# Two-layer block: banded attention, expert FFN, selective scan, gated FFN

A Trainium2 kernel in raw Bass, and a series of changes to it. Each change is traced through the code, then its result is given.

Five engine programs in one `nc.Block()` set up weights and then run `Fori(0, B)`, one batch element per trip, each gated by `batch_end`. Ordering is by semaphores whose counts run on across batches, so waits are written with indices such as `v = b * TILES + i`. `CREDIT` gives some semaphores a starting count, which gpsimd adds before its first `batch_end` increment. In the attention loop the tensor engine writes scores to PSUM banks 0 to 3 and weighted values to bank 4, the scalar engine takes exponentials into `pt`, and the vector engine normalises bank 4 into `att`. In the state loop the tensor engine broadcasts rows into banks 0 to 3 and accumulates into banks 4 to 7, the scalar engine writes `bs` and `dA`, gpsimd writes `dBu`, and the vector engine scans and writes `hc`.

## The inputs

The reference program's inputs, by name, type and shape:

~~~text
L0_attn_x: float32 [4, 1024, 128]
L0_attn_Wqkv: float32 [128, 384]
L0_attn_bqkv: float32 [384]
L0_attn_Wout: float32 [128, 128]
L0_attn_bout: float32 [128]
L0_ffn_wqkv: float32 [24, 128]
L0_ffn_w1: float32 [8, 704, 128]
L0_ffn_w2: float32 [8, 128, 352]
L1_attn_W_in: float32 [128, 512]
L1_attn_conv_k: float32 [4, 128, 256]
L1_attn_conv_b: float32 [256]
L1_attn_W_x: float32 [256, 96]
L1_attn_W_dt: float32 [64, 256]
L1_attn_b_dt: float32 [256]
L1_attn_A_log: float32 [256, 16]
L1_attn_D: float32 [256]
L1_attn_W_out: float32 [256, 128]
L1_ffn_w_gate: float32 [352, 128]
L1_ffn_w_up: float32 [352, 128]
L1_ffn_w_down: float32 [128, 352]
~~~

## The kernel

This version passes the check below. Parts that the changes do not touch are left out, as marked.

~~~python
from contextlib import ExitStack
import numpy as np
import concourse.bass as bass
from concourse import mybir
F32 = mybir.dt.float32
BF16 = mybir.dt.bfloat16
I32 = mybir.dt.int32
U32 = mybir.dt.uint32
ALU = mybir.AluOpType
ACT = mybir.ActivationFunctionType
AX = mybir.AxisListType
P = 128
B, N = 4, 1024
TILES = N // P
HALF = N // 2
HEADS, DH = 16, 8
BAND = 64
NPAD = N + 2 * BAND
SETS = 2
HPS = HEADS // SETS
EXPERTS, F = 8, 352
CH = [(0, 128), (128, 128), (256, 96)]
DI, NST, DTR, TAPS = 256, 16, 64, 4
BLK = 16
NEG = -1.0e30
R_VALID = 9 * DH
R_MAX = R_VALID + 1
K_QK = R_VALID + 1
K_ALL = R_MAX + 3
FULL = 1024
def program(nc, x, Wqkv, bqkv, Wout, bout, wr, w1, w2, W_in, conv_k, conv_b, W_x, W_dt, b_dt, A_log, Dp, W_out,
            w_gate, w_up, w_down, out):
    parts_d = nc.dram_tensor("parts_d", [2, 3, P, N], BF16, kind="Internal").ap()
    rows_d = nc.dram_tensor("rows_d", [2, HPS * NPAD], BF16, kind="Internal").ap()
    maxp_d = nc.dram_tensor("maxp_d", [3, HEADS, N], BF16, kind="Internal").ap()
    with ExitStack() as ctx:
        def sb(name, shape, dt=F32, where=ctx):
            return where.enter_context(nc.sbuf_tensor(name, shape, dt))
        def sem(name):
            return ctx.enter_context(nc.semaphore(name))
# ... lines 41 to 47 left out
        wdt_in = sb("wdt_in", [P, 2, DTR])
        wbc_in = sb("wbc_in", [P, 2, 3, 2 * NST])
        wdt_s = sb("wdt_s", [DTR, DI])
        wo2_s = sb("wo2_s", [P, 2, P])
        wguT = sb("wguT", [P, 2 * F])
        wdT = sb("wdT", [P, 3, P])
        sel = sb("sel", [96, 2 * NST, P], BF16)
        ident = sb("ident", [P, P])
        identb = sb("identb", [P, P], BF16)
# ... lines 57 to 64 left out
        D_s = sb("D_s", [P, 2])
        A_s = sb("A_s", [P, 2, NST])
        iota8 = sb("iota8", [P, EXPERTS])
        eps_s = sb("eps_s", [P, 1])
# ... lines 69 to 133 left out
        with ExitStack() as stg:
            st1 = [sb(f"st1_{i}", [P, 6, P], F32, stg) for i in range(2)]
            st2 = [sb(f"st2_{i}", [P, F], F32, stg) for i in range(2)]
            stg_s = sb("stg_s", [P, 6, P], F32, stg)
            std_s = sb("std_s", [P, F], F32, stg)
            wr_s = sb("wr_s", [3 * EXPERTS, P], F32, stg)
            tw = sb("tw", [P, 6 * P], F32, stg)
            am_w = sb("am_w", [P, 48], F32, stg)
            ri_w = sb("ri_w", [P, 48], F32, stg)
            al_s = sb("al_s", [P, 2, NST], F32, stg)
            rows = sb("rows", [1, HPS * NPAD], BF16, stg)
            ones_row = sb("ones_row", [1, HPS * NPAD], BF16, stg)
        ps = ctx.enter_context(nc.psum_tensor("ps", [P, 8, 512], F32))
        def bank(i, n=1):
            return ps[:, i:i + n, :].rearrange("p a b -> p (a b)")
        S = {}
        def sg_(name):
            if name not in S:
                S[name] = sem(name)
            return S[name]
        for name in ("w_in", "cst", "st_free", "st_tr", "st_cp", "q_w", "q_wc", "wg_t", "wg_c", "a_neg", "pad", "rowset",
                     "settled", "rowdma", "rowout", "stz", "x_in", "ln", "ln_c", "std_r", "xn_r", "xnT_p", "xnT_r", "qk_p", "full_r", "v_p", "v_r", "rt_p", "rt_r",
                     "hi_r", "rest1_r", "mid_r", "lo_r", "part_out", "stack_in", "rexp_i", "rexp_o", "rout", "two_i", "two_o",
                     "score_r", "ag_p", "sa_r", "h_r", "o_p", "o_r", "s1_p", "max_r", "nmT_p", "nmT_r", "mp_r", "mp_out", "mp_in",
                     "s2_p", "p_r", "pv_p", "den_r", "att_r", "attT_p", "attT_r", "wo_p", "x1_r",
                     "in_p", "in_r", "conv_p", "u_r", "dbc_p", "dbc_r", "bcp_r", "bch", "dt_p", "z_r", "sp_r", "dl_r", "du_r",
                     "bb_p", "bb_r", "cc_p", "dA_r", "dBu_r", "h_s", "hc_r", "y_p", "y_r", "yg_r",
                     "ffx", "xq_r", "xqT_p", "xqT_r", "gu_p", "sg_r", "hb_r", "ffh", "hq_r", "hqT_p", "hqT_r",
                     "dn_p", "res_r", "o_out", "batch_end"):
            sg_(name)
        S["st_in"] = [sem("st_in0"), sem("st_in1")]
        block = ctx.enter_context(nc.Block())
        def settle(eng):
            eng.sem_inc(S["settled"], 1)
        def quantise(dve, chain, v, t, am, ri, scale_nb):
            n = scale_nb
            v3 = v.rearrange("p (n k) -> p n k", k=BLK)
            t3 = t.rearrange("p (n k) -> p n k", k=BLK)
# ... lines 172 to 182 left out
        def _(sp):
            ctx.enter_context(nc.allow_non_contiguous_dma(reason="biases and per-channel constants, a few KB"))
            W = []
            for dst, src in (
# ... lines 187 to 194 left out
                (wr_s[:, :], wr),
                (stg_s[:, 0:2, :], w_gate[0:256, :].rearrange("(c p) d -> p c d", p=P)),
                (stg_s[0:96, 2, :], w_gate[256:F, :]),
                (stg_s[:, 3:5, :], w_up[0:256, :].rearrange("(c p) d -> p c d", p=P)),
                (stg_s[0:96, 5, :], w_up[256:F, :]),
                (std_s[:, :], w_down),
            ) + tuple((wbc_in[:, :, r, :], W_x[:, DTR:].rearrange("(h p) c -> p h c", p=P)) for r in range(3)):
                sp.dma_start(dst, src).then_inc(S["w_in"], 16)
                W.append(1)
            assert len(W) == N_W
            for e in range(EXPERTS):
                if e >= 2:
                    sp.wait_ge(S["st_tr"], 9 * (e - 1))
                d = st1[e % 2]
                sp.dma_start(d[:, 0:2, :], w1[e, 0:256, :].rearrange("(c p) d -> p c d", p=P)).then_inc(S["st_in"][e % 2], 16)
                sp.dma_start(d[0:96, 2, :], w1[e, 256:F, :]).then_inc(S["st_in"][e % 2], 16)
                sp.dma_start(d[:, 3:5, :], w1[e, F:F + 256, :].rearrange("(c p) d -> p c d", p=P)).then_inc(S["st_in"][e % 2], 16)
                sp.dma_start(d[0:96, 5, :], w1[e, F + 256:2 * F, :]).then_inc(S["st_in"][e % 2], 16)
                sp.dma_start(st2[e % 2][:, :], w2[e]).then_inc(S["st_in"][e % 2], 16)
            sp.wait_ge(S["st_cp"], 3 * EXPERTS)
            sp.wait_ge(S["wg_c"], 3)
            sp.wait_ge(S["rowset"], 3)
            sp.wait_ge(S["a_neg"], 2)
            sp.dma_start(rows_d[0:1, :], rows[:, :]).then_inc(S["rowout"], 16)
            sp.dma_start(rows_d[1:2, :], ones_row[:, :]).then_inc(S["rowout"], 16)
            sp.wait_ge(S["rowout"], 32)
            sp.sem_inc(S["batch_end"], 1)
            with sp.Fori(0, B) as b:
                sp.wait_ge(S["batch_end"], 5 * b + 5)
                sp.dma_start(x_b[:, :, :], x[bass.ds(b, 1), :, :].rearrange("o (i p) d -> p (o i) d", p=P)).then_inc(S["x_in"], 16)
                sp.wait_ge(S["pad"], b * SETS + SETS)
                for s in range(SETS):
                    sp.dma_start(qs[s][R_VALID:R_VALID + 1, :, :], rows_d[1:2, 0:HPS * N].rearrange("o (h t) -> o h t", h=HPS)).then_inc(S["rowdma"], 16)
# ... lines 228 to 244 left out
                sp.wait_ge(S["mp_r"], b * 3 + 3)
                sp.dma_start(maxp_d.rearrange("j h n -> h j n"), mpart[:, :, :]).then_inc(S["mp_out"], 16)
                sp.wait_ge(S["mp_out"], b * 16 + 16)
                for s in range(SETS):
                    sp.dma_start(qs[s][R_MAX:R_MAX + 3, :, :], maxp_d[:, s * HPS:(s + 1) * HPS, :]).then_inc(S["mp_in"], 16)
                sp.wait_ge(S["res_r"], b * TILES + TILES)
                sp.dma_start(out[bass.ds(b, 1), :, :].rearrange("o (i p) d -> p (o i) d", p=P), res[:, :, :]).then_inc(S["o_out"], 16)
                sp.wait_ge(S["o_out"], b * 16 + 16)
                sp.sem_inc(S["batch_end"], 1)
        @block.gpsimd
        def _(pool):
            n = 0
            def c(ins):
                nonlocal n
                n += 1
                ins.then_inc(S["cst"], 1)
                pool.wait_ge(S["cst"], n)
            c(pool.memset(ident[:, :], 0.0))
            c(pool.affine_select(out=ident[:, :], in_=ident[:, :], compare_op=ALU.not_equal, fill=1.0, base=0,
                                 pattern=[[-1, P]], channel_multiplier=1))
            c(pool.tensor_copy(identb[:, :], ident[:, :]))
            c(pool.memset(mask_q[:, :], 0.0))
            c(pool.affine_select(out=mask_q[:, :], in_=mask_q[:, :], compare_op=ALU.is_ge, fill=NEG, base=0,
                                 pattern=[[1, 2 * P]], channel_multiplier=-1))
            c(pool.affine_select(out=mask_q[:, :], in_=mask_q[:, :], compare_op=ALU.is_ge, fill=NEG, base=2 * BAND,
                                 pattern=[[-1, 2 * P]], channel_multiplier=1))
            c(pool.memset(mask_k[:, :], 0.0))
            c(pool.affine_select(out=mask_k[:, 0:P], in_=mask_k[:, 0:P], compare_op=ALU.is_ge, fill=NEG, base=0,
                                 pattern=[[-1, P]], channel_multiplier=1))
            c(pool.affine_select(out=mask_k[:, P:2 * P], in_=mask_k[:, P:2 * P], compare_op=ALU.is_ge, fill=NEG, base=0,
                                 pattern=[[1, P]], channel_multiplier=-1))
            c(pool.memset(zerob[:, :], 0.0))
            c(pool.memset(eps_s[:, :], 1e-5))
            c(pool.memset(one_s[:, :], 1.0))
            c(pool.iota(iota8[:, :], pattern=[[1, EXPERTS]], base=0, channel_multiplier=0, allow_small_or_imprecise_dtypes=True))
            c(pool.memset(sel[:, :, :], 0.0))
            for j in range(3):
                c(pool.affine_select(out=sel[:, :, :], in_=sel[:, :, :], compare_op=ALU.not_equal, fill=1.0, base=-32 * j,
                                     pattern=[[-1, 2 * NST], [0, P]], channel_multiplier=1))
            c(pool.memset(xnT[:, :], 0.0))
            assert n == N_CST
            pool.memset(rows[:, :], 0.0).then_inc(S["rowset"], 1)
            pool.memset(ones_row[:, :], 1.0).then_inc(S["rowset"], 1)
            pool.wait_ge(S["rowset"], 2)
            r3 = rows[0:1, :].rearrange("p (h t) -> p h t", h=HPS)
            pool.memset(r3[:, :, 0:BAND], NEG)
            pool.memset(r3[:, :, BAND + N:NPAD], NEG).then_inc(S["rowset"], 1)
            for name, k in CREDIT.items():
                pool.sem_inc(S[name], k)
            pool.sem_inc(S["batch_end"], 1)
            with pool.Fori(0, B) as b:
                pool.wait_ge(S["batch_end"], 5 * b + 5)
                settle(pool)
                for s in range(SETS):
                    pool.memset(ks[s][:, :, 0:BAND], 0.0)
                    pool.memset(ks[s][:, :, BAND + N:NPAD], 0.0).then_inc(S["pad"], 1)
                for a in range(2):
                    pool.wait_ge(S["hi_r"], b * 2 + a + 1)
                    pool.tensor_tensor(rest[:, :], full[:, :], part[:, 0, :], ALU.subtract).then_inc(S["rest1_r"], 1)
                    pool.wait_ge(S["mid_r"], b * 2 + a + 1)
                    pool.tensor_tensor(part[:, 2, :], rest[:, :], part[:, 1, :], ALU.subtract).then_inc(S["lo_r"], 1)
                pool.wait_ge(S["du_r"], b * 2 + 2)
                settle(pool)
                with pool.Fori(0, NST // 2) as n2:
                    for j in range(2):
                        pool.wait_ge(S["bb_r"], b * NST + n2 * 2 + j + 1)
                        for g in range(2):
                            k = (b * NST + n2 * 2 + j) * 2 + g
                            pool.wait_ge(S["h_s"], k)
                            pool.tensor_tensor(dBu[g][:, :], du[:, g, :], bs[j][:, :], ALU.mult).then_inc(S["dBu_r"], 1)
                pool.sem_inc(S["batch_end"], 1)
        @block.scalar
        def _(act):
            act.wait_ge(S["w_in"], 16 * N_W)
            act.activation(A_s[:, :, :], al_s[:, :, :], ACT.Exp).then_inc(S["a_neg"], 1)
            for e in range(EXPERTS):
                for k, (bk, w) in enumerate(((0, F), (1, F), (2, 384))):
                    act.wait_ge(S["st_tr"], 9 * e + 3 * k + 3)
                    if k < 2:
                        act.copy(w1T[:, e, k * F:(k + 1) * F], bank(3 * (e % 2) + bk)[:, 0:w]).then_inc(S["st_cp"], 1)
                    else:
                        act.copy(w2T[:, e, 0:2, :], bank(3 * (e % 2) + bk)[:, 0:2 * P].rearrange("p (c h) -> p c h", c=2))
                        act.copy(w2T[0:96, e, 2, :], bank(3 * (e % 2) + bk)[0:96, 2 * P:3 * P]).then_inc(S["st_cp"], 1)
            act.wait_ge(S["wg_t"], 7)
            act.copy(wguT[:, :], ps[:, 6:8, 0:F]).then_inc(S["wg_c"], 1)
            act.wait_ge(S["wg_t"], 10)
            act.copy(wdT[:, 0:2, :], bank(0)[:, 0:256].rearrange("p (c h) -> p c h", c=2))
            act.copy(wdT[0:96, 2, :], bank(0)[0:96, 256:384]).then_inc(S["wg_c"], 1)
            act.copy(wrT[:, :], bank(1)[:, 0:24]).then_inc(S["wg_c"], 1)
            act.sem_inc(S["batch_end"], 1)
            with act.Fori(0, B) as b:
                act.wait_ge(S["batch_end"], 5 * b + 5)
                def layer_norm(k):
                    act.wait_ge(S["ln"], b * 2 + k + 1)
                    act.activation(std[:, :], mv[:, :, 1], ACT.Sqrt, bias=eps_s[:, :]).then_inc(S["std_r"], 1)
                    for h in range(2):
                        act.wait_ge(S["xnT_p"], b * 4 + 2 * k + h + 1)
                        act.copy(xnT[:, BAND + h * HALF:BAND + (h + 1) * HALF], bank(h)).then_inc(S["xnT_r"], 1)
# ... lines 343 to 365 left out
                with act.Fori(0, TILES) as i:
                    v = b * TILES + i
                    for g in range(4):
                        act.wait_ge(S["s2_p"], v * 4 + g + 1)
                        act.wait_ge(S["pv_p"], v * 4 + g + 1)
                        act.activation(pt[g % 2][:, :, :, :], bank(2 * (g % 2), 2), ACT.Exp, scale=float(DH) ** -0.5).then_inc(S["p_r"], 1)
                for h in range(2):
                    act.wait_ge(S["attT_p"], b * 2 + h + 1)
# ... lines 374 to 381 left out
                for g in range(2):
                    act.wait_ge(S["conv_p"], b * 2 + g + 1)
                    act.activation(u[:, g, :], bank(2 * (1 + g) + 2, 2), ACT.Silu, bias=cb_s[:, g:g + 1]).then_inc(S["u_r"], 1)
                act.wait_ge(S["dbc_p"], b * 2 + 1)
                act.copy(dtr[:, :], bank(0, 2)[0:DTR, :]).then_inc(S["dbc_r"], 1)
                act.wait_ge(S["dbc_p"], b * 2 + 2)
                act.copy(bc[:, :], bank(2, 2)[0:96, :]).then_inc(S["dbc_r"], 1)
                act.wait_ge(S["z_r"], b * 2 + 2)
                act.activation(delta[:, :, :], delta[:, :, :], ACT.Exp).then_inc(S["sp_r"], 1)
                act.wait_ge(S["sp_r"], b * 2 + 1)
                act.activation(delta[:, :, :], delta[:, :, :], ACT.Ln, bias=one_s[:, :]).then_inc(S["sp_r"], 1)
                act.wait_ge(S["dl_r"], b + 1)
                settle(act)
                with act.Fori(0, NST // 2) as n2:
                    for j in range(2):
                        v = b * NST + n2 * 2 + j
                        act.wait_ge(S["bb_p"], v + 1)
                        act.wait_ge(S["dBu_r"], v * 2 - 2 + 2)
                        act.copy(bs[j][:, :], bank(0, 2)).then_inc(S["bb_r"], 1)
                        for g in range(2):
                            act.wait_ge(S["h_s"], v * 2 + g)
                            act.activation(dA[g][:, :], delta[:, g, :], ACT.Exp,
                                           scale=A_s[:, g, bass.ds(n2 * 2 + j, 1)]).then_inc(S["dA_r"], 1)
                for i in range(TILES):
                    act.wait_ge(S["xqT_p"], b * TILES + i + 1)
                    act.copy(xqT[i % 2][:, :], bank(i % 2)[:, 0:P]).then_inc(S["xqT_r"], 1)
                    act.wait_ge(S["gu_p"], b * TILES + i + 1)
                    act.activation(sg[i % 2][:, :], bank(2 + 2 * (i % 2))[:, 0:F], ACT.Silu).then_inc(S["sg_r"], 1)
                for i in range(TILES):
                    act.wait_ge(S["hqT_p"], b * TILES + i + 1)
                    act.copy(hqT[i % 2][:, 0:2, :], bank(i % 2)[:, 0:2 * P].rearrange("p (c t) -> p c t", c=2))
                    act.copy(hqT[i % 2][0:96, 2, :], bank(i % 2)[0:96, 2 * P:3 * P]).then_inc(S["hqT_r"], 1)
                act.sem_inc(S["batch_end"], 1)
        @block.tensor
        def _(pe):
            pe.wait_ge(S["cst"], N_CST)
            for e in range(EXPERTS):
                pe.wait_ge(S["st_in"][e % 2], 16 * 5 * (e // 2 + 1))
                if e >= 2:
                    pe.wait_ge(S["st_cp"], 3 * (e - 1))
                for k in range(2):
                    for c, (f0, m) in enumerate(CH):
                        pe.transpose(bank(3 * (e % 2) + k)[:, f0:f0 + m], st1[e % 2][0:m, 3 * k + c, :], ident[0:m, 0:m]).then_inc(S["st_tr"], 1)
                for c, (f0, m) in enumerate(CH):
                    pe.transpose(bank(3 * (e % 2) + 2)[0:m, c * P:(c + 1) * P], st2[e % 2][:, f0:f0 + m], ident[:, :]).then_inc(S["st_tr"], 1)
            pe.wait_ge(S["q_w"], 18)
            for k in range(2):
                for c, (f0, m) in enumerate(CH):
                    pe.transpose(bank(6 + k)[:, f0:f0 + m], stg_s[0:m, 3 * k + c, :], ident[0:m, 0:m]).then_inc(S["wg_t"], 1)
            pe.wait_ge(S["st_cp"], 3 * EXPERTS)
            pe.transpose(bank(1)[:, 0:24], wr_s[:, :], ident[0:24, 0:24]).then_inc(S["wg_t"], 1)
            for c, (f0, m) in enumerate(CH):
                pe.transpose(bank(0)[0:m, c * P:(c + 1) * P], std_s[:, f0:f0 + m], ident[:, :]).then_inc(S["wg_t"], 1)
            pe.wait_ge(S["wg_c"], 3)
            pe.sem_inc(S["batch_end"], 1)
            with pe.Fori(0, B) as b:
                pe.wait_ge(S["batch_end"], 5 * b + 5)
                def layer_norm(k):
                    pe.wait_ge(S["xn_r"], b * 2 + k + 1)
                    for h in range(2):
                        for i in range(4):
                            t = pe.transpose(bank(h)[:, i * P:(i + 1) * P], xn[:, 4 * h + i, :], ident[:, :])
                        t.then_inc(S["xnT_p"], 1)
                    pe.wait_ge(S["xnT_r"], b * 4 + 2 * k + 2)
# ... lines 446 to 462 left out
                with pe.Fori(0, 2) as tb:
                    v = b * 2 + tb
                    def down(e):
                        pe.wait_ge(S["h_r"], v * 24 + 3 * e + 3)
                        pe.wait_ge(S["o_r"], v * 8 + e - 1 + 2)
                        for s in range(4):
                            for c, (f0, m) in enumerate(CH):
                                t = pe.matmul(bank(6 + e % 2)[:, s * P:(s + 1) * P], hT[e % 2][0:m, c, s * P:(s + 1) * P],
                                              w2T[0:m, e, c, :], start=(c == 0), stop=(c == 2))
                        t.then_inc(S["o_p"], 1)
# ... lines 473 to 490 left out
                with pe.Fori(0, TILES) as i:
                    v = b * TILES + i
                    for g in range(4):
                        pe.wait_ge(S["max_r"], v * 4 + g - 1 + 2)
                        for hh in range(4):
                            s, h = divmod(g * 4 + hh, HPS)
# ... lines 497 to 499 left out
                        t.then_inc(S["s1_p"], 1)
                pe.wait_ge(S["max_r"], (b + 1) * TILES * 4 + 2)
                for i in range(TILES):
                    t = pe.transpose(bank(4 + i // 4)[0:HEADS, (i % 4) * P:(i % 4 + 1) * P], negmax[:, i, :], ident[:, :])
                t.then_inc(S["nmT_p"], 1)
                pe.wait_ge(S["mp_in"], (b + 1) * 32)
                pe.wait_ge(S["nmT_r"], b + 1)
                settle(pe)
                with pe.Fori(0, TILES) as i:
                    v = b * TILES + i
                    def scores(g):
                        pe.wait_ge(S["p_r"], v * 4 + g - 1 + 2)
                        for hh in range(4):
                            s, h = divmod(g * 4 + hh, HPS)
                            o = bank(2 * (g % 2) + hh // 2)[:, (hh % 2) * 256:(hh % 2) * 256 + 256]
                            q = qs[s][0:K_ALL, h, bass.ds(i * P, P)]
                            pe.matmul(o, identb[:, :], mask_k[:, :], start=True, stop=False)
                            pe.matmul(o[:, 0:P], ks[s][0:K_ALL, h, bass.ds(i * P, P)], q, start=False, stop=False)
                            t = pe.matmul(o[:, P:2 * P], ks[s][0:K_ALL, h, bass.ds(i * P + P, P)], q, start=False, stop=True)
                        t.then_inc(S["s2_p"], 1)
                    def values(g):
                        pe.wait_ge(S["p_r"], v * 4 + g + 1 + 2)
                        if g == 0:
                            pe.wait_ge(S["att_r"], v)
                        for hh in range(4):
                            hd = g * 4 + hh
                            o = bank(4)[:, hd * 9:hd * 9 + 9]
                            pe.matmul(o, pt[g % 2][:, hh, 0, :], vaug[:, bass.ds(i, 1), hd, :], start=True, stop=False)
                            t = pe.matmul(o, pt[g % 2][:, hh, 1, :], vaug[:, bass.ds(i + 1, 1), hd, :], start=False, stop=True)
                        t.then_inc(S["pv_p"], 1)
                    scores(0)
                    for g in range(1, 4):
                        scores(g)
                        values(g - 1)
                    values(3)
                pe.wait_ge(S["att_r"], (b + 1) * TILES)
                for h in range(2):
                    for i in range(4):
                        t = pe.transpose(bank(4 + h)[:, i * P:(i + 1) * P], att[:, 4 * h + i, :, :].rearrange("p h c -> p (h c)"), ident[:, :])
                    t.then_inc(S["attT_p"], 1)
                for h in range(2):
                    pe.wait_ge(S["attT_r"], b * 2 + h + 1)
                    for i in range(4 * h, 4 * h + 4):
                        t = pe.matmul(bank(6 + h)[:, (i % 4) * P:(i % 4 + 1) * P], attT[:, i * P:(i + 1) * P], wout_s[:, :], start=True, stop=True)
                    t.then_inc(S["wo_p"], 1)
                layer_norm(1)
                for g in range(4):
                    if g >= 2:
                        pe.wait_ge(S["in_r"], b * 4 + g - 1)
                    for h in range(2):
                        t = pe.matmul(bank(2 + 2 * (g % 2) + h), win_s[:, g * P:(g + 1) * P], xnT[:, BAND + h * HALF:BAND + (h + 1) * HALF],
                                      start=True, stop=True)
                    t.then_inc(S["in_p"], 1)
# ... lines 553 to 569 left out
                        t = pe.matmul(bank(2 + h)[0:96, :], wbc_in[:, g, :, :].rearrange("p r c -> p (r c)"), u[:, g, h * HALF:(h + 1) * HALF],
                                      start=(g == 0), stop=(g == 1))
                t.then_inc(S["dbc_p"], 1)
                pe.wait_ge(S["dbc_r"], b * 2 + 1)
                for g in range(2):
                    for h in range(2):
                        t = pe.matmul(bank(4 + 2 * g + h), wdt_s[:, g * P:(g + 1) * P], dtr[:, h * HALF:(h + 1) * HALF], start=True, stop=True)
                    t.then_inc(S["dt_p"], 1)
                pe.wait_ge(S["z_r"], b * 2 + 2)
                pe.wait_ge(S["bcp_r"], b + 1)
                for k in range(4):
                    pe.matmul(bank(4 + k), identb[:, :], zerob[:, :], start=True, stop=False)
                settle(pe)
                with pe.Fori(0, NST // 2) as n2:
                    for j in range(2):
                        v = b * NST + n2 * 2 + j
                        st = n2 * 2 + j
                        pe.wait_ge(S["bb_r"], v)
                        for h in range(2):
                            t = pe.matmul(bank(h), sel[:, bass.ds(st, 1), :].rearrange("p o c -> p (o c)"), bcp[:, h * HALF:(h + 1) * HALF],
                                          start=True, stop=True)
                        t.then_inc(S["bb_p"], 1)
                        pe.wait_ge(S["hc_r"], v * 2)
                        for h in range(2):
                            t = pe.matmul(bank(2 + h), sel[:, bass.ds(st + NST, 1), :].rearrange("p o c -> p (o c)"),
                                          bcp[:, h * HALF:(h + 1) * HALF], start=True, stop=True)
                        t.then_inc(S["cc_p"], 1)
                        for g in range(2):
                            pe.wait_ge(S["hc_r"], v * 2 + g + 1)
                            for h in range(2):
                                t = pe.matmul(bank(4 + 2 * g + h), ident[:, :], hc[g][:, h * HALF:(h + 1) * HALF], start=False, stop=False)
                            t.then_inc(S["y_p"], 1)
                for k in range(4):
                    t = pe.matmul(bank(4 + k), identb[:, :], zerob[:, :], start=False, stop=True)
                t.then_inc(S["y_r"], 1)
                pe.wait_ge(S["xq_r"], b + 1)
                for i in range(TILES):
                    if i >= 2:
                        pe.wait_ge(S["xqT_r"], b * TILES + i - 1)
                    pe.transpose(bank(i % 2)[:, 0:P], xq[:, i, :], ident[:, :]).then_inc(S["xqT_p"], 1)
                    pe.wait_ge(S["xqT_r"], b * TILES + i + 1)
                    if i >= 2:
                        pe.wait_ge(S["hb_r"], b * TILES + i - 1)
                    for k in range(2):
                        t = pe.matmul(bank(2 + 2 * (i % 2) + k)[:, 0:F], xqT[i % 2][:, :], wguT[:, k * F:(k + 1) * F], start=True, stop=True)
                    t.then_inc(S["gu_p"], 1)
# ... lines 616 to 635 left out
        def _(dve):
            qn = 0
            def wchain(ins):
                nonlocal qn
                qn += 1
                ins.then_inc(S["q_w"], 1)
                dve.wait_ge(S["q_w"], qn)
            for c in (2, 5):
                dve.memset(stg_s[96:P, c, :], 0.0).then_inc(S["stz"], 1)
            dve.wait_ge(S["stz"], 2)
            dve.wait_ge(S["w_in"], 16 * N_W)
            quantise(dve, wchain, stg_s[:, :, :].rearrange("p c d -> p (c d)"), tw[:, :], am_w[:, :], ri_w[:, :], 48)
            quantise(dve, wchain, std_s[:, :], tw[:, 0:F], am_w[:, 0:F // BLK], ri_w[:, 0:F // BLK], F // BLK)
            assert qn == 18
            dve.wait_ge(S["a_neg"], 1)
            dve.tensor_scalar(A_s[:, :, :], A_s[:, :, :], -1.0, None, ALU.mult).then_inc(S["a_neg"], 1)
            dve.sem_inc(S["batch_end"], 1)
            with dve.Fori(0, B) as b:
                dve.wait_ge(S["batch_end"], 5 * b + 5)
                cn = 0
                def link(ins):
                    nonlocal cn
                    cn += 1
                    ins.then_inc(S["ln_c"], 1)
                    dve.wait_ge(S["ln_c"], b * N_LINK + cn)
# ... lines 661 to 679 left out
                def split(a):
                    dve.wait_ge(S["full_r"], b * 2 + a + 1)
                    dve.tensor_copy(part[:, 0, :], full[:, :]).then_inc(S["hi_r"], 1)
                    dve.wait_ge(S["rest1_r"], b * 2 + a + 1)
                    dve.tensor_copy(part[:, 1, :], rest[:, :]).then_inc(S["mid_r"], 1)
# ... lines 685 to 731 left out
                with dve.Fori(0, 2) as tb:
                    v = b * 2 + tb
                    def gather(e):
                        dve.wait_ge(S["o_p"], v * 8 + e + 1)
                        for s in range(4):
                            xa = x_b[:, bass.ds(tb * 4 + s, 1), :].rearrange("p o d -> p (o d)")
                            if s == 0 and e:
                                dve.wait_ge(S["o_r"], v * 8 + e + 2)
                            t = dve.scalar_tensor_tensor(out=xa, in0=bank(6 + e % 2)[:, s * P:(s + 1) * P],
                                                         scalar=score[:, bass.ds(tb * 4 + s, 1), e], in1=xa, op0=ALU.mult, op1=ALU.add)
                        t.then_inc(S["o_r"], 1)
                    for e in range(EXPERTS):
                        for c, (f0, m) in enumerate(CH):
# ... lines 745 to 751 left out
                with dve.Fori(0, TILES) as i:
                    v = b * TILES + i
                    for g in range(4):
                        dve.wait_ge(S["s1_p"], v * 4 + g + 1)
                        dve.tensor_reduce(negmax[:, bass.ds(i, 1), 4 * g:4 * g + 4].rearrange("p o h -> p (o h)"),
                                          bank(2 * (g % 2), 2).rearrange("p (h k) -> p h k", h=4), AX.X, ALU.max,
                                          negate=True).then_inc(S["max_r"], 1)
                dve.wait_ge(S["nmT_r"], b + 1)
                dve.tensor_copy(mpart[:, 0, :], mT[:, :]).then_inc(S["mp_r"], 1)
# ... lines 761 to 766 left out
                with dve.Fori(0, TILES) as i:
                    v = b * TILES + i
                    dve.wait_ge(S["pv_p"], v * 4 + 4 + 2)
                    o3 = bank(4)[:, 0:HEADS * 9].rearrange("p (h c) -> p h c", h=HEADS)
                    dve.reciprocal(den[:, :], o3[:, :, DH]).then_inc(S["den_r"], 1)
                    dve.wait_ge(S["den_r"], v + 1)
                    dve.tensor_tensor(att[:, bass.ds(i, 1), :, :].rearrange("p o h c -> p (o h) c"), o3[:, :, 0:DH],
                                      den[:, :].unsqueeze(2).broadcast_to([P, HEADS, DH]), ALU.mult).then_inc(S["att_r"], 1)
                dve.wait_ge(S["o_r"], (b + 1) * 16 + 2)
                for h in range(2):
                    dve.wait_ge(S["wo_p"], b * 2 + h + 1)
# ... lines 778 to 788 left out
                link(dve.tensor_copy(bch[:, :], bcr[:, :]))
                link(dve.tensor_copy(bcp[32:64, :], bch[32:64, :]))
                dve.tensor_tensor(bcp[64:96, :], bcr[64:96, :], bch[64:96, :], ALU.subtract).then_inc(S["bcp_r"], 1)
                for g in range(2):
                    dve.wait_ge(S["dt_p"], b * 2 + g + 1)
                    dve.tensor_scalar(delta[:, g, :], bank(4 + 2 * g, 2), bdt_s[:, g:g + 1], 20.0, ALU.add, ALU.min).then_inc(S["z_r"], 1)
                dve.wait_ge(S["sp_r"], b * 2 + 2)
                dve.tensor_scalar(delta[:, :, :], delta[:, :, :], 0.001, 0.1, ALU.max, ALU.min).then_inc(S["dl_r"], 1)
                dve.wait_ge(S["dl_r"], b + 1)
                for g in range(2):
                    dve.tensor_tensor(du[:, g, :], delta[:, g, :], u[:, g, :], ALU.mult).then_inc(S["du_r"], 1)
                settle(dve)
                with dve.Fori(0, NST // 2) as n2:
                    for j in range(2):
                        v = b * NST + n2 * 2 + j
                        for g in range(2):
                            dve.wait_ge(S["dA_r"], v * 2 + g + 1)
                            dve.wait_ge(S["dBu_r"], v * 2 + g + 1 + 2)
                            dve.tensor_tensor_scan(hs[g][:, :], dA[g][:, :], dBu[g][:, :], 0.0, ALU.mult, ALU.add).then_inc(S["h_s"], 1)
                            dve.wait_ge(S["h_s"], v * 2 + g + 1 + 1)
                            dve.wait_ge(S["cc_p"], v + 1)
                            dve.wait_ge(S["y_p"], v * 2 - 2 + g + 1 + 1)
                            dve.tensor_tensor(hc[g][:, :], hs[g][:, :], bank(2, 2), ALU.mult).then_inc(S["hc_r"], 1)
                dve.wait_ge(S["y_r"], b + 1)
                for g in range(2):
                    link(dve.scalar_tensor_tensor(out=yg[:, g, :], in0=u[:, g, :], scalar=D_s[:, g:g + 1], in1=bank(4 + 2 * g, 2),
                                                  op0=ALU.mult, op1=ALU.add))
                    dve.tensor_tensor(yg[:, g, :], yg[:, g, :], sres[:, g, :], ALU.mult).then_inc(S["yg_r"], 1)
                nb = TILES * P // BLK
                xf, tf = xq[:, :, :].rearrange("p i d -> p (i d)"), tq[:, :, :].rearrange("p i d -> p (i d)")
                hf = hb[:, :, :].rearrange("p i d -> p (i d)")
                link(dve.tensor_copy(xf, xn[:, :, :].rearrange("p i d -> p (i d)")))
                quantise(dve, link, xf, tf[:, 0:TILES * P], amax[:, 0:nb], rinv[:, 0:nb], nb)
                dve.sem_inc(S["xq_r"], 1)
                for i in range(TILES):
                    dve.wait_ge(S["sg_r"], b * TILES + i + 1)
                    dve.tensor_tensor(hb[:, i, :], sg[i % 2][:, :], bank(3 + 2 * (i % 2))[:, 0:F], ALU.mult).then_inc(S["hb_r"], 1)
                dve.wait_ge(S["hb_r"], (b + 1) * TILES)
                nh = TILES * F // BLK
                quantise(dve, link, hf, tf, amax[:, 0:nh], rinv[:, 0:nh], nh)
                dve.sem_inc(S["hq_r"], 1)
                for i in range(TILES):
                    dve.wait_ge(S["dn_p"], b * TILES + i + 1)
                    dve.tensor_tensor(res[:, i, :], x_b[:, i, :], bank(2 + i % 2)[:, 0:P], ALU.add).then_inc(S["res_r"], 1)
                dve.wait_ge(S["res_r"], (b + 1) * TILES)
                assert cn == N_LINK, cn
                dve.sem_inc(S["batch_end"], 1)
N_W = 23
N_CST = 18
N_LINK = 51
CREDIT = {"pv_p": 2, "p_r": 2, "max_r": 2, "o_r": 2, "y_p": 1, "dBu_r": 2, "h_s": 1}
_INS = ['L0_attn_x', 'L0_attn_Wqkv', 'L0_attn_bqkv', 'L0_attn_Wout', 'L0_attn_bout', 'L0_ffn_wqkv', 'L0_ffn_w1', 'L0_ffn_w2',
        'L1_attn_W_in', 'L1_attn_conv_k', 'L1_attn_conv_b', 'L1_attn_W_x', 'L1_attn_W_dt', 'L1_attn_b_dt', 'L1_attn_A_log',
        'L1_attn_D', 'L1_attn_W_out', 'L1_ffn_w_gate', 'L1_ffn_w_up', 'L1_ffn_w_down']
def kernel(**inputs):
    import concourse.bacc as bacc
    from concourse.bass_utils import run_bass_kernel_spmd
    nc = bacc.Bacc("TRN2", target_bir_lowering=False, num_devices=1)
    arrays, args = {}, []
    for name in _INS:
        a = np.ascontiguousarray(inputs[name])
        arrays[f"in_{name}"] = a
        args.append(nc.dram_tensor(f"in_{name}", a.shape, mybir.dt.from_np(a.dtype), kind="ExternalInput").ap())
    args.append(nc.dram_tensor("out_0", (B, N, P), F32, kind="ExternalOutput").ap())
    program(nc, *args)
    r = run_bass_kernel_spmd(nc, [arrays], core_ids=[0])
    return r.results[0]["out_0"]
~~~

## The check

Each version is built for the chip and then run in the instruction-level simulator with its race detector on. The run must end, and the outputs must be finite and agree with the reference within bounds. A version can fail by a data race (a PSUM bank conflict among them), a semaphore race, a deadlock, NaN or inf, wrong values, a read of memory that it has not written, or a refusal by the build. The simulator fills memory that was never written with NaN and refuses most reads of bytes that still belong to an earlier tile.

## Change 1, to the kernel above

~~~diff
--- before.py
+++ after.py
@@ -307,10 +307,10 @@
                 settle(pool)
                 with pool.Fori(0, NST // 2) as n2:
                     for j in range(2):
-                        pool.wait_ge(S["bb_r"], b * NST + n2 * 2 + j + 1)
+                        pool.wait_ge(S["bb_r"], b * NST + n2 * 2 + j + 1 + 1)
                         for g in range(2):
                             k = (b * NST + n2 * 2 + j) * 2 + g
-                            pool.wait_ge(S["h_s"], k)
+                            pool.wait_ge(S["h_s"], k - 1 + 2)
                             pool.tensor_tensor(dBu[g][:, :], du[:, g, :], bs[j][:, :], ALU.mult).then_inc(S["dBu_r"], 1)
                 pool.sem_inc(S["batch_end"], 1)
         @block.scalar
@@ -520,7 +520,7 @@
                     def values(g):
                         pe.wait_ge(S["p_r"], v * 4 + g + 1 + 2)
                         if g == 0:
-                            pe.wait_ge(S["att_r"], v)
+                            pe.wait_ge(S["att_r"], v + 1)
                         for hh in range(4):
                             hd = g * 4 + hh
                             o = bank(4)[:, hd * 9:hd * 9 + 9]
@@ -532,7 +532,7 @@
                         scores(g)
                         values(g - 1)
                     values(3)
-                pe.wait_ge(S["att_r"], (b + 1) * TILES)
+                pe.wait_ge(S["att_r"], (b + 1) * TILES + 1)
                 for h in range(2):
                     for i in range(4):
                         t = pe.transpose(bank(4 + h)[:, i * P:(i + 1) * P], att[:, 4 * h + i, :, :].rearrange("p h c -> p (h c)"), ident[:, :])
@@ -584,18 +584,18 @@
                     for j in range(2):
                         v = b * NST + n2 * 2 + j
                         st = n2 * 2 + j
-                        pe.wait_ge(S["bb_r"], v)
+                        pe.wait_ge(S["bb_r"], v + 1)
                         for h in range(2):
                             t = pe.matmul(bank(h), sel[:, bass.ds(st, 1), :].rearrange("p o c -> p (o c)"), bcp[:, h * HALF:(h + 1) * HALF],
                                           start=True, stop=True)
                         t.then_inc(S["bb_p"], 1)
-                        pe.wait_ge(S["hc_r"], v * 2)
+                        pe.wait_ge(S["hc_r"], v * 2 + 1)
                         for h in range(2):
                             t = pe.matmul(bank(2 + h), sel[:, bass.ds(st + NST, 1), :].rearrange("p o c -> p (o c)"),
                                           bcp[:, h * HALF:(h + 1) * HALF], start=True, stop=True)
                         t.then_inc(S["cc_p"], 1)
                         for g in range(2):
-                            pe.wait_ge(S["hc_r"], v * 2 + g + 1)
+                            pe.wait_ge(S["hc_r"], v * 2 + g + 1 + 1)
                             for h in range(2):
                                 t = pe.matmul(bank(4 + 2 * g + h), ident[:, :], hc[g][:, h * HALF:(h + 1) * HALF], start=False, stop=False)
                             t.then_inc(S["y_p"], 1)
@@ -803,11 +803,11 @@
                         v = b * NST + n2 * 2 + j
                         for g in range(2):
                             dve.wait_ge(S["dA_r"], v * 2 + g + 1)
-                            dve.wait_ge(S["dBu_r"], v * 2 + g + 1 + 2)
+                            dve.wait_ge(S["dBu_r"], v * 2 + g + 1 + 3)
                             dve.tensor_tensor_scan(hs[g][:, :], dA[g][:, :], dBu[g][:, :], 0.0, ALU.mult, ALU.add).then_inc(S["h_s"], 1)
-                            dve.wait_ge(S["h_s"], v * 2 + g + 1 + 1)
+                            dve.wait_ge(S["h_s"], v * 2 + g + 1 + 2)
                             dve.wait_ge(S["cc_p"], v + 1)
-                            dve.wait_ge(S["y_p"], v * 2 - 2 + g + 1 + 1)
+                            dve.wait_ge(S["y_p"], v * 2 - 1 + g + 2)
                             dve.tensor_tensor(hc[g][:, :], hs[g][:, :], bank(2, 2), ALU.mult).then_inc(S["hc_r"], 1)
                 dve.wait_ge(S["y_r"], b + 1)
                 for g in range(2):
@@ -836,7 +836,7 @@
 N_W = 23
 N_CST = 18
 N_LINK = 51
-CREDIT = {"pv_p": 2, "p_r": 2, "max_r": 2, "o_r": 2, "y_p": 1, "dBu_r": 2, "h_s": 1}
+CREDIT = {"pv_p": 2, "p_r": 2, "max_r": 2, "o_r": 2, "y_p": 2, "dBu_r": 3, "h_s": 2, "bb_r": 1, "hc_r": 1, "att_r": 1}
 _INS = ['L0_attn_x', 'L0_attn_Wqkv', 'L0_attn_bqkv', 'L0_attn_Wout', 'L0_attn_bout', 'L0_ffn_wqkv', 'L0_ffn_w1', 'L0_ffn_w2',
         'L1_attn_W_in', 'L1_attn_conv_k', 'L1_attn_conv_b', 'L1_attn_W_x', 'L1_attn_W_dt', 'L1_attn_b_dt', 'L1_attn_A_log',
         'L1_attn_D', 'L1_attn_W_out', 'L1_ffn_w_gate', 'L1_ffn_w_up', 'L1_ffn_w_down']
~~~

The change raises the starting credits of `y_p`, `dBu_r` and `h_s` by one, gives `bb_r`, `hc_r` and `att_r` a credit of one, and rewrites waits on the gpsimd, tensor and vector engines. Two things are to be checked: whether each rewritten wait demands the same number of real increments as before, and whether the scalar engine's waits on `dBu_r` and `h_s` protect `bs[j]` and `dA[g]` until their readers finish.

Gpsimd adds `CREDIT` before its own `batch_end` increment, and every engine waits for `batch_end` 5 before its loop. The gpsimd `h_s` wait goes from k less 1 to k + 1 less 2. On the vector engine `dBu_r` and `h_s` each gain 1 against 1 more credit, and `y_p` goes from 2v + g less 1 to 2v + g + 1 less 2. The `bb_r`, `hc_r` and `att_r` waits gain 1 against a new credit of 1. Every rewritten wait demands the same real increments as before.

The scalar waits are unchanged, so `dBu_r` now asks for 2v - 3 where the readers of `bs[j]` end at 2v - 2. `h_s` asks for 2v + g - 2 where the scan of `dA[g]` is number 2v + g - 1. Before both stands `act.wait_ge(S["bb_p"], v + 1)`. The tensor engine issues that matmul after state v - 1's `hc_r` wait, 2v real. The vector engine issues that last `hc` product after 2v real increments of `dBu_r` and of `h_s`. Both counts cover the readers.

Verdict: it passes the check.

Result: the version passed the check.

## Change 2, to the kernel above

~~~diff
--- before.py
+++ after.py
@@ -520,7 +520,7 @@
                     def values(g):
                         pe.wait_ge(S["p_r"], v * 4 + g + 1 + 2)
                         if g == 0:
-                            pe.wait_ge(S["att_r"], v)
+                            pe.wait_ge(S["att_r"], v + 1)
                         for hh in range(4):
                             hd = g * 4 + hh
                             o = bank(4)[:, hd * 9:hd * 9 + 9]
~~~

The change raises by one the `att_r` count for which the tensor engine waits before `values(0)` of each tile. Two things are to be checked: whether `att_r` can reach `v + 1` before the tensor engine has issued the `pv_p` increments of tile `v`, and whether the vector engine's reads of `bank(4)` for the previous tile finish before `values(0)` overwrites it.

`att_r` has no entry in `CREDIT` and gains one per tile, on the vector engine's `tensor_tensor` into `att`. That instruction stands behind `dve.wait_ge(S["pv_p"], v * 4 + 4 + 2)`. For v = 0 the count is 6, and the credit supplies 2, so all four `values(g)` of the tile must finish first. The tensor engine runs `scores(0)` and `scores(1)`, then enters `values(0)`. Its `p_r` wait for 3 is met by the credit of 2 and the first exponential. It then asks for `att_r` 1 while `att_r` is 0.

So `pv_p` stays at 2, the vector engine stays at its wait for 6, and `att_r` stays at 0: each engine waits for the other. The scalar engine finishes g = 0 and g = 1 and stops at `s2_p` 3, since only two score groups were issued.

The vector reads of `bank(4)` for tile v - 1 end with `att_r` increment v, which a wait for v + 1 includes. No early overwrite is possible; the extra count is tile v's own result, and the program deadlocks in its first tile.

Verdict: it deadlocks.

Result: the version deadlocked.

~~~text
DeadlockException: Deadlock detected!
simulate(): machine quiescent with 6 timeline(s) still parked — deadlock:
  Core 0: PE waits for DVE, DVE waits for PE.
  The program has branches, so an instruction said to be still to come may never run.
  Core 0: PE is stuck at I-3397 (FusedRegOps, just before kernel.py:527): att_r (Sem157) is 0 and must be >= 1. DVE I-3018 (TensorTensor, kernel.py:773) would add 1, but comes 3 instructions after I-3014, where DVE is stuck.
  Core 0: DVE is stuck at I-3014 (Reciprocal, kernel.py:771): pv_p (Sem155) is 2 and must be >= 6. PE I-1735 (Matmult, kernel.py:528) would add 1, but comes 15 instructions after I-3397, where PE is stuck; 3 more instructions would add to it.
[cut]
~~~

## Change 3, on top of change 1

~~~diff
--- before.py
+++ after.py
@@ -396,10 +396,10 @@
                     for j in range(2):
                         v = b * NST + n2 * 2 + j
                         act.wait_ge(S["bb_p"], v + 1)
-                        act.wait_ge(S["dBu_r"], v * 2 - 2 + 2)
+                        act.wait_ge(S["dBu_r"], v * 2 - 2 + 3)
                         act.copy(bs[j][:, :], bank(0, 2)).then_inc(S["bb_r"], 1)
                         for g in range(2):
-                            act.wait_ge(S["h_s"], v * 2 + g)
+                            act.wait_ge(S["h_s"], v * 2 + g - 1 + 2)
                             act.activation(dA[g][:, :], delta[:, g, :], ACT.Exp,
                                            scale=A_s[:, g, bass.ds(n2 * 2 + j, 1)]).then_inc(S["dA_r"], 1)
                 for i in range(TILES):
~~~

The change raises by one the counts for which the scalar engine waits on `dBu_r` before writing `bs[j]` and on `h_s` before writing `dA[g]`. Two things are to be checked: whether the `dBu_r` wait, less its credit of 3, covers both reads of `bs[j]` from two states earlier, and whether the `h_s` wait, less its credit of 2, covers the previous scan of `dA[g]`.

Gpsimd increments `dBu_r` twice per state, once for each product that reads `bs[j]`. As j alternates, the earlier user of the same buffer is state v - 2, with increments 2v - 3 and 2v - 2. The wait is for `v * 2 - 2 + 3`, which less the credit of 3 is 2v - 2. Both reads have finished before the scalar copy writes `bs[j]`.

`h_s` gains one per scan, and the scan of `dA[g]` in state v - 1 is number 2(v - 1) + g + 1 = 2v + g - 1. The wait is for `v * 2 + g - 1 + 2`, which less the credit of 2 is the same number, so the previous scan has read `dA[g]`.

Neither wait can block for good. The scalar engine has already passed `bb_p` v + 1, and the tensor engine issues that matmul only after 2v real `hc_r` increments. The last of those follows 2v real increments of both `dBu_r` and `h_s`. At v = 0 the waits ask for 1, then 1 and 2, which the credits supply.

Verdict: it passes the check.

Result: the version passed the check.

## Change 4, to the kernel above

~~~diff
--- before.py
+++ after.py
@@ -396,10 +396,10 @@
                     for j in range(2):
                         v = b * NST + n2 * 2 + j
                         act.wait_ge(S["bb_p"], v + 1)
-                        act.wait_ge(S["dBu_r"], v * 2 - 2 + 2)
+                        act.wait_ge(S["dBu_r"], v * 2 - 2 + 3)
                         act.copy(bs[j][:, :], bank(0, 2)).then_inc(S["bb_r"], 1)
                         for g in range(2):
-                            act.wait_ge(S["h_s"], v * 2 + g)
+                            act.wait_ge(S["h_s"], v * 2 + g - 1 + 2)
                             act.activation(dA[g][:, :], delta[:, g, :], ACT.Exp,
                                            scale=A_s[:, g, bass.ds(n2 * 2 + j, 1)]).then_inc(S["dA_r"], 1)
                 for i in range(TILES):
~~~

The change raises by one the counts for which the scalar engine waits on `dBu_r` before writing `bs[j]` and on `h_s` before writing `dA[g]`, with `CREDIT` unchanged. Two things are to be checked: whether `dBu_r` can reach `v * 2 + 1` before `bs[j]` of state `v` is written, and whether `h_s` can reach `v * 2 + g + 1` before `dA[g]` of that state is written.

The `dBu_r` wait becomes 2v + 1, which less the credit of 2 is 2v - 1, the first product of state v - 1. The scalar engine has by then passed `bb_p` v + 1. The tensor engine issues that matmul after `hc_r` 2v, and the vector engine issues `hc` number 2v after 2v real `dBu_r` and 2v real `h_s` increments. So the count is already there, and at v = 0 the credit supplies the 1 asked for. It also includes 2v - 2, the last reader of `bs[j]`.

The `h_s` wait becomes 2v + g + 1, less the credit of 1 a demand for 2v + g scans. For g = 0 the 2v scans of earlier states are done, as above. For g = 1 the demand is scan 2v + 1, that of `dA[0]` in state v. It needs `dA_r` 2v + 1, from the activation just issued, and gpsimd's first product. That product needs `bb_r` v + 1, from the copy already issued, and 2v - 1 scans. None of these needs `dA[1]` of state v, so the wait ends. It also covers scan 2v + g - 1, the last reader of `dA[g]`.

Verdict: it passes the check.

Result: the version passed the check.

## Change 5, on top of change 3

~~~diff
--- before.py
+++ after.py
@@ -520,7 +520,7 @@
                     def values(g):
                         pe.wait_ge(S["p_r"], v * 4 + g + 1 + 2)
                         if g == 0:
-                            pe.wait_ge(S["att_r"], v + 1)
+                            pe.wait_ge(S["att_r"], v)
                         for hh in range(4):
                             hd = g * 4 + hh
                             o = bank(4)[:, hd * 9:hd * 9 + 9]
~~~

The change lowers by one the `att_r` count for which the tensor engine waits before `values(0)` of each tile, with the `att_r` credit left at 1. Two things are to be checked: whether the vector engine has finished reading `bank(4)` for tile `v - 1` before `values(0)` writes it, and whether the `att_r` wait after the loop covers every tile of `att` before the transposes.

`att_r` starts at 1 and gains one per tile on the `tensor_tensor` into `att`, the last vector read of `bank(4)` for that tile. `pe.wait_ge(S["att_r"], v)` therefore asks for v - 1 real increments, which cover reads through tile v - 2. The reads of tile v - 1 end with increment v and are not covered. The other wait in `values(0)` is on `p_r`, which comes from the scalar exponentials. Those wait on `s2_p` and `pv_p`, both incremented by the tensor engine, so that path never passes through the vector engine.

While the vector engine reads `o3` to form `att` of tile v - 1, the tensor engine may thus issue the `start=True` matmul of tile v into `bank(4)`, on the same 128 partitions. The Trainium skill's page on PSUM states that two engines on one bank and quadrant collide, and that colliding reads mostly return wrong data.

After the loop the wait is `(b + 1) * TILES + 1`, less the credit every tile through this batch, so the transposes read a finished `att`. The race lies inside the loop.

Verdict: it fails with a data race.

Result: the version failed with a data race.

~~~text
PsumBankConflict: PSUM bank conflict (core 0): PE WRITE(ps) and the earlier DVE READ(ps) both use PSUM bank 4, partitions 0-31, and nothing orders them: the earlier instruction is DVE instruction #240 and engine PE is only synchronized with DVE instructions through #238. Two engines may not access one 2048-byte PSUM bank within the same 32-partition quadrant at the same time, reads included and whether or not their bytes overlap (here partitions 0-127 on DVE and 0-127 on PE): the bank is one single-ported RAM per partition and the hardware does not arbitrate. On trn2 the NEFF runs to completion and NRT reports TRAINIUM_NC_ERROR_TYPE_PSUM_COLLISION (NRT_EXEC_COMPLETED_WITH_ERR, code 1004), a colliding read can return corrupted data and a colliding Activation or DVE write is mostly dropped; measured for every pairing of a PE write, an Activation read or write and a DVE read or write in one block, clean across quadrants and across banks. Order the two with a semaphore wait, or put them on different banks. (neuron-cc's scheduler fences such pairs, in a pass concourse does not run; Tile serializes the accesses to each PSUM bank.)
[cut]
~~~
